# A change to a kernel

A Trainium2 kernel in raw Bass. Each change is traced through the code before it is run; then its result is given, and at the end why.

## The inputs

The reference program's inputs, by name, type and shape:

~~~text
x: float32 [16, 256, 256]
ctx_1024: float32 [16, 256, 256]
mask_BxS2_bk0: bool [16, 256]
mask_1x1xSxS2_ik0: int32 [1, 1, 256, 256]
g_xattn: float32 [4]
g_ffn: float32 [4]
L0_xattn_ln_x_g: float32 [256]
L0_xattn_ln_x_b: float32 [256]
L0_xattn_ln_l_g: float32 [256]
L0_xattn_ln_l_b: float32 [256]
L0_xattn_Wq: float32 [256, 1024]
L0_xattn_Wkv: float32 [256, 2048]
L0_xattn_Wout: float32 [1024, 256]
L0_xattn_ln_o_g: float32 [256]
L0_xattn_ln_o_b: float32 [256]
L0_ffn_Wq: float32 [256, 256]
L0_ffn_bq: float32 [256]
L0_ffn_Wk: float32 [256, 256]
L0_ffn_bk: float32 [256]
L0_ffn_Wv: float32 [256, 256]
L0_ffn_bv: float32 [256]
L0_ffn_Wp: float32 [256, 256]
L0_ffn_bp: float32 [256]
L0_ffn_Wr: float32 [15, 256]
L0_ffn_br: float32 [15]
L0_ffn_Ws: float32 [2, 256]
L0_ffn_bs: float32 [2]
L0_ffn_temperature: float32 [16, 1, 1]
L0_ffn_query_embedding: float32 [16, 1, 16]
L1_xattn_W_out: float32 [256, 256]
L1_xattn_b_out: float32 [256]
L1_ffn_gate_w: float32 [256, 32]
L1_ffn_shared_gate_w: float32 [256, 512]
L1_ffn_shared_up_w: float32 [256, 512]
L1_ffn_shared_down_w: float32 [512, 256]
L1_ffn_routed_gate_w: float32 [32, 256, 512]
L1_ffn_routed_up_w: float32 [32, 256, 512]
L1_ffn_routed_down_w: float32 [32, 512, 256]
L2_xattn_w_sim: float32 [768]
L2_xattn_b_sim: float32 [1]
L2_xattn_W_qv: float32 [1024, 256]
L2_xattn_b_qv: float32 [256]
L2_ffn_Win: float32 [256, 64]
L2_ffn_bin_: float32 [64]
L2_ffn_W1: float32 [64, 16]
L2_ffn_b1: float32 [64, 16]
L2_ffn_W2: float32 [64, 16]
L2_ffn_b2: float32 [64]
L2_ffn_Wout: float32 [64, 256]
L2_ffn_bout: float32 [256]
L3_xattn_w_out: float32 [256, 256]
L3_xattn_b_out: float32 [256]
L3_ffn_router_w: float32 [32, 256]
L3_ffn_router_bias: float32 [32]
L3_ffn_gate_w: float32 [32, 128, 256]
L3_ffn_up_w: float32 [32, 128, 256]
L3_ffn_down_w: float32 [32, 256, 128]
L3_ffn_sgate_w: float32 [512, 256]
L3_ffn_sup_w: float32 [512, 256]
L3_ffn_sdown_w: float32 [256, 512]
~~~

## The kernel

This version passes the check below. Parts that the changes do not touch are left out, as marked.

~~~python
from contextlib import ExitStack
import concourse.bass as bass
from concourse import mybir
P = 128
F32 = mybir.dt.float32
BF16 = mybir.dt.bfloat16
F16 = mybir.dt.float16
I32 = mybir.dt.int32
U32 = mybir.dt.uint32
U8 = mybir.dt.uint8
ALU = mybir.AluOpType
ACT = mybir.ActivationFunctionType
# ... lines 13 to 57 left out
def build(nc, a, out, B, stages):
# ... lines 59 to 62 left out
    with top:
# ... lines 64 to 75 left out
        ring = top.enter_context(nc.psum_tensor("ring", [P, RING, 1024], F32))
# ... lines 77 to 79 left out
        earlier = sb(top, "earlier", [P, P], BF16)
# ... lines 81 to 172 left out
        def on(b):
            return 0 <= b < B
# ... lines 175 to 180 left out
        if "A" in stages:
            with ExitStack() as ph:
# ... lines 183 to 261 left out
                n_order, v_order = [], []
# ... lines 263 to 272 left out
                for i in range(B + 2):
                    f, c0 = i - 1, i - 2
                    v_order += [("c", "av", c0, 0), ("c", "av", c0, 1), ("c", "HT", c0), ("cp", c0)] * on(c0)
                    v_order += [("fxT", f), ("fq", f), ("fv", f)] * on(f)
                    v_order += [("eT", c0), ("lg", c0), ("rk", c0)] * on(c0)
                    v_order += [("f", "av", f, 0), ("f", "av", f, 1), ("f", "HT", f), ("gate", f), ("fp", f)] * on(f)
                with Stage() as ctx:
                    wr = Rotation(w_order, 3, [sem(ctx, f"a_w_full{i}") for i in range(3)], [sem(ctx, f"a_w_taken{i}") for i in range(3)])
                    nr = Rotation(n_order, 2, [sem(ctx, f"a_n_full{i}") for i in range(2)], [sem(ctx, f"a_n_taken{i}") for i in range(2)])
                    vr = Rotation(v_order, 1, [sem(ctx, "a_v_full")], [sem(ctx, "a_v_taken")])
# ... lines 283 to 350 left out
                    def _(sp):
# ... lines 352 to 368 left out
                        for i in range(B + 2):
# ... lines 370 to 381 left out
                            if on(c0):
                                vr.wait_taken(sp, ("eT", c0))
# ... lines 384 to 386 left out
                            if on(i - 1):
                                nr.wait_full(sp, ("f", "T", i - 1, 7))
                                sp.dma_start(k_t[:], a["ctx_keys"][i - 1]).then_inc(c_keys_loaded, 16)
                                vr.wait_full(sp, ("f", "av", i - 1, 1))
# ... lines 391 to 450 left out
                    def _(pe):
# ... lines 452 to 631 left out
                        def values_out(k, b, g):
                            name = (k, "av", b, g // 2)
# ... lines 634 to 650 left out
                        def turn_out(k, b):
                            nr.wait_room(pe, (k, "O", b))
                            vr.wait_taken(pe, (k, "av", b, 1))
# ... lines 654 to 660 left out
                        def e_turn(b):
                            pe.wait_ge(e_ready, b + 1)
                            vr.wait_room(pe, ("eT", b))
                            turn_tiles(("eT", b), heads)
                        def e_logits(b):
                            vr.wait_taken(pe, ("eT", b))
# ... lines 667 to 674 left out
                        def beside(i, p):
# ... lines 676 to 731 left out
                            if on(c0):
                                if p == 17:
                                    e_turn(c0)
# ... lines 735 to 803 left out
                    def _(act):
# ... lines 805 to 860 left out
                        def narrow_exps(k, b, tiles):
                            for i in tiles:
# ... lines 863 to 866 left out
                                elif i // 2 == 3:
                                    vr.wait_full(act, (k, "av", b, 0))
                                act.activation(probs[:, i % 4, :, :, :].rearrange("p j k n -> p (j k n)"), nslot(name), ACT.Exp,
                                               scale=HD ** -0.5 if k == "c" else 1.0).then_inc(nr.taken(name), 1)
                        def values_out(k, b, n):
                            name = (k, "av", b, n)
# ... lines 873 to 884 left out
                        def beside(i, p):
                            f, c0 = i - 1, i - 2
                            if on(c0):
# ... lines 888 to 896 left out
                                if p == 18:
                                    copy_tiles(("eT", c0), heads_t[:])
# ... lines 899 to 1721 left out
        if "C" in stages:
            with ExitStack() as ph:
# ... lines 1724 to 1770 left out
                o_t = sb(ph, "c_o_t", [P, 4, 256])
                k_t = [sb(ph, f"c_k_t{i}", [P, 4, 256]) for i in range(3)]
                probs = sb(ph, "c_probs", [P, 4, 2, 2, 256])
                spare = rb.chosen[:].rearrange("p k t e -> p (k t e)").bitcast(F32)
                junk = [spare[:, 0:256], spare[:, 256:512], ws[:, 3840:4096], sb(ph, "c_junk", [P, 256])[:]]
                x_e = [last_rows, routed, ws[:, 3072:3072 + 2 * (D + 8)].rearrange("p (t d) -> p t d", t=2)]
                hidden = probs[:].rearrange("p s j k n -> p (s j k n)").rearrange("p (s i n) -> p s i n", s=2, i=4)
                s_tanh = queries_t[:].rearrange("p s g n -> p (s g n)").rearrange("p (s n) -> p s n", s=4)
                units, first_group = [], T // 4 - LEAD
                for g in range(first_group, T // 4 + 1):
                    for n in range(4):
                        if g < T // 4:
                            units += [("sg", 4 * g + n), ("su", 4 * g + n)]
                        if g > first_group:
                            units += [("dn", 4 * (g - 1) + n)]
                places = [(-4, 7)] * 7 + [(-3, q) for q in range(1, 8)] + [(-2, q) for q in range(1, 8)] + [(-1, q) for q in range(1, 5)]
                fill = {}
                for n, name in enumerate(units):
                    fill.setdefault(places[len(places) * n // len(units)], []).append(name)
                def filled(i, q):
                    return fill.get((i, q), [])
                def pairs_filled(first, last):
                    return [("sgu", name[1]) for place in sorted(fill) if first <= place <= last for name in fill[place] if name[0] == "sg"]
                x_order, f_order, s_order, t_order = [], [], [], []
                g_order = pairs_filled((-4, 0), (-3, 7)) + [("mask",)] + pairs_filled((-2, 0), (-1, 7))
                v_order = [("dn", t // 2) for t in range(4 * first_group, T, 2)]
                for i in range(-4, B + 4):
# ... lines 1798 to 1804 stand in the diff
                    x_order += [(n, b) for n in ("cN", "simc", "sim", "best", "AT", "hq", "bcol", "hbar", "qv")]
                with Stage() as ctx:
                    xr = Rotation(x_order, 2, [sem(ctx, f"c_x_full{i}") for i in range(2)], [sem(ctx, f"c_x_taken{i}") for i in range(2)])
                    fr = Rotation(f_order, 1, [sem(ctx, "c_f_full")], [sem(ctx, "c_f_taken")])
                    gr = Rotation(g_order, 2, [sem(ctx, f"c_g_full{i}") for i in range(2)], [sem(ctx, f"c_g_taken{i}") for i in range(2)])
                    sr = Rotation(s_order, 1, [sem(ctx, "c_s_full")], [sem(ctx, "c_s_taken")])
                    tr = Rotation(t_order, 1, [sem(ctx, "c_t_full")], [sem(ctx, "c_t_taken")])
                    vr = Rotation(v_order, 1, [sem(ctx, "c_v_full")], [sem(ctx, "c_v_taken")])
                    context_loaded = [sem(ctx, f"c_context_loaded{i}") for i in range(2)]
                    linked = sem(ctx, "c_linked")
                    x_asked, x_given = sem(ctx, "c_x_root_asked"), sem(ctx, "c_x_root_given")
                    f_asked, f_given = sem(ctx, "c_f_root_asked"), sem(ctx, "c_f_root_given")
                    n_asked, n_given = sem(ctx, "c_n_root_asked"), sem(ctx, "c_n_root_given")
                    x_normed = sem(ctx, "c_x_normed_ready")
                    x_shifted = sem(ctx, "c_x_queries_shifted")
                    x_max = sem(ctx, "c_x_max_ready")
                    x_divided = sem(ctx, "c_x_weights_divided")
                    x_best_max = sem(ctx, "c_x_best_max_ready")
                    x_soft = sem(ctx, "c_x_soft_ready")
                    x_folded = sem(ctx, "c_x_feats_folded")
                    f_ready = sem(ctx, "c_f_normed_ready")
                    f_hidden_ready = sem(ctx, "c_f_hidden_ready")
                    turned_loaded = sem(ctx, "c_turned_context_loaded")
                    keys_loaded = [sem(ctx, f"c_keys_loaded{i}") for i in range(3)]
                    values_loaded = [sem(ctx, f"c_values_loaded{i}") for i in range(2)]
                    y_gathered = [sem(ctx, f"c_y_gathered{i}") for i in range(2)]
                    e_asked, e_given = sem(ctx, "c_e_root_asked"), sem(ctx, "c_e_root_given")
# ... lines 1832 to 1849 left out
                    next_out_full = sem(ctx, "c_next_out_full")
# ... lines 1851 to 1875 left out
                    def _(sp):
# ... lines 1877 to 1895 left out
                        for i in range(-3, B + 4):
# ... lines 1897 to 1903 left out
                            if on(i - 2) and on(i):
                                vr.wait_full(sp, ("av", i - 2, 1))
# ... lines 1906 to 1912 left out
                            if on(i - 3):
                                vr.wait_taken(sp, ("eT", i - 3))
# ... lines 1915 to 1923 left out
                    def _(pool):
# ... lines 1925 to 1931 left out
                        def step(i, s):
                            if on(i):
                                sr.wait_full(pool, ("S", i, s))
                            elif on(i - 1):
                                tr.wait_full(pool, ("T", i - 1, s))
                        def scatter(b, m):
                            if 0 <= b < B - 2:
                                pool.wait_ge(e_placed, b + 1)
                                scatter_rows(pool, b, m % 2, m // 2, x_e[b % 3], e_scattered[b % 3])
                        for t in range(2):
                            gather(0, t)
                        pool.memset(q_pads[:], 0.0).then_inc(made, 1)
                        pool.tensor_copy(ident_bf[:], ident[:]).then_inc(made, 1)
                        pool.iota(places_of_tokens[:], [[P, 2], [2 * P, 4]], base=rd.NB * P, channel_multiplier=1,
                                  allow_small_or_imprecise_dtypes=True).then_inc(made, 1)
                        for i in range(-4, B + 4):
                            if on(i + 2):
                                root(f_norm, f_asked, f_given, i + 2)
                            step(i, 0)
                            scatter(i - 5, 4)
                            step(i, 1)
                            scatter(i - 5, 5)
                            if on(i + 1):
                                root(n_norm, n_asked, n_given, i + 1)
                            step(i, 2)
                            scatter(i - 5, 6)
                            step(i, 3)
# ... lines 1959 to 1964 stand in the diff
                            if on(i + 5):
                                gather(i + 5, 0)
# ... lines 1967 to 1977 stand in the diff
                    @block.tensor
                    def _(pe):
                        def shared(i, q):
                            for name in filled(i, q):
                                if name[0] == "dn":
                                    t = name[1]
                                    g, m, full = t // 4, t // 4 - first_group, ("dn", t // 2)
                                    if t % 4 == 0:
                                        for n in range(4):
                                            gr.wait_taken(pe, ("sgu", 4 * g + n))
                                    if t % 2 == 0:
                                        vr.wait_room(pe, full)
                                    for n in range(4):
                                        ins = pe.matmul(vbank[:, 256 * (t % 2):256 * (t % 2) + 256], hidden[:, m % 2, n, P * (t % 4):P * (t % 4) + P],
                                                        ws[:, 2048 + D * n:2048 + D * n + D], start=(n == 0), stop=(n == 3), skip_group_check=True)
                                    if t % 2 == 1:
                                        ins.then_inc(vr.full(full), 1)
                                else:
                                    g, n, j, full = name[1] // 4, name[1] % 4, int(name[0] == "su"), ("sgu", name[1])
                                    m = g - first_group
                                    if j == 0:
                                        gr.wait_room(pe, full)
                                    for c in range(C):
                                        w0 = 1024 * j + 512 * c + P * n
                                        ins = pe.matmul(gslot(full)[:, 512 * j:512 * j + 512], ws[:, w0:w0 + P], xt[m % 2][:, c, :],
                                                        start=(c == 0), stop=(c == C - 1), skip_group_check=True)
                                    if j == 1:
# ... lines 2005 to 2131 left out
                        def next_in(n):
                            if n == 0:
                                pe.wait_ge(next_loaded, 48)
                                sr.wait_taken(pe, ("S", B - 1, 7))
                            if n == 1:
                                xr.wait_taken(pe, ("hbar", B - 1))
                                xr.wait_taken(pe, ("qv", B - 1))
                            if n >= 2:
                                pe.wait_ge(next_in_taken, n - 1)
                            for j in range(2):
                                for c in range(C):
                                    w0 = 1024 * j + 512 * c + P * n
                                    ins = pe.matmul(ring[:, 2 * (n % 2), 512 * j:512 * j + 512], ws[:, w0:w0 + P], xt[0][:, c, :],
                                                    start=(c == 0), stop=(c == C - 1), skip_group_check=True)
                            ins.then_inc(next_in_full, 1)
                        def next_out(t):
                            if t == 0:
                                tr.wait_taken(pe, ("O", B - 1))
                                pe.wait_ge(next_in_taken, 4)
                            for n in range(4):
                                ins = pe.matmul(tbank[:, 256 * t:256 * t + 256], hidden[:, 0, n, P * t:P * t + P], ws[:, 2048 + D * n:2048 + D * n + D],
                                                start=(n == 0), stop=(n == 3), skip_group_check=True)
                            ins.then_inc(next_out_full, 1)
# ... lines 2155 to 2184 left out
                        def n_values_out(b, g):
                            name = ("av", b, g // 2)
# ... lines 2187 to 2201 left out
                        def n_turn_out(b):
                            tr.wait_room(pe, ("O", b))
                            vr.wait_taken(pe, ("av", b, 1))
# ... lines 2205 to 2222 left out
                        def e_turn(b):
                            pe.wait_ge(e_ready, b + 1)
                            vr.wait_room(pe, ("eT", b))
                            for c in range(C):
                                for t in range(2):
                                    ins = pe.transpose(vbank[:, 256 * c + P * t:256 * c + P * t + P], x_e[b % 3][:, t, c * P:(c + 1) * P], ident[:])
                            ins.then_inc(vr.full(("eT", b)), 1)
                        def e_logits(b):
                            vr.wait_taken(pe, ("eT", b))
# ... lines 2232 to 2241 left out
                        for i in range(-4, B + 4):
                            sn, tn, done, e1, e2 = i, i - 1, i - 2, i - 3, i - 4
# ... lines 2244 to 2254 left out
                            if on(x2):
                                x_project(x2, 0)
                            if on(done):
                                n_values_out(done, 3)
                            if i == B + 1:
                                next_in(0)
                            if on(sn):
                                n_queries_in(sn)
                            if on(tn):
                                n_queries_again(tn)
                            if on(x2):
                                x_project(x2, 1)
                            fill(i, 4)
                            if on(done):
                                n_turn_out(done)
                            if i == B + 1:
                                next_in(1)
                            if on(sn):
                                n_scores(sn, 0, None, None)
                            if on(x1):
                                x_turn(x1)
                            if on(f2):
                                f_out(f2)
                            fill(i, 6)
                            if on(sn) or on(tn):
                                n_scores(sn if on(sn) else None, 1, tn if on(tn) else None, 0)
# ... lines 2281 to 2288 stand in the diff
                            if on(f2):
                                f_project(f2)
                            if on(sn) or on(tn):
                                n_scores(sn if on(sn) else None, 2, tn if on(tn) else None, 1)
                            if on(e2):
                                e_count(e2)
                            if on(x1):
                                x_sim(x1)
                            shared(i, 2)
                            fill(i, 6)
# ... lines 2299 to 2308 stand in the diff
                                x_best(x1)
                            shared(i, 3)
                            if on(sn) or on(tn):
                                n_scores(sn if on(sn) else None, 4, tn if on(tn) else None, 3)
                            if on(tn):
                                n_values_out(tn, 0)
                            if on(f1):
                                f_turn(f1)
                            if on(x1):
                                x_weights(x1)
                            shared(i, 4)
                            if on(sn) or on(tn):
                                n_scores(sn if on(sn) else None, 5, tn if on(tn) else None, 4)
                            if on(tn):
                                n_values_out(tn, 1)
                            if on(f1):
                                f_in(f1)
                            if on(x1):
                                x_columns(x1)
                                x_hat(x1)
# ... lines 2329 to 2340 stand in the diff
                            if on(tn):
                                n_values_out(tn, 2)
                            fill(i, 6 * (not on(tn)))
                            if on(e1):
# ... lines 2345 to 2352 stand in the diff
                        def e_turn(b):
                            vr.wait_full(act, ("eT", b))
                            if b >= 1:
                                act.wait_ge(e_turned_stored, 16 * b)
                            act.activation(e_t[:].rearrange("p c n -> p (c n)"), vbank, ACT.Copy).then_inc(vr.taken(("eT", b)), 1)
                        def e_exps(b):
                            act.wait_ge(e_topped, 2 * b + 2)
                            for t in range(2):
                                act.activation(rd.exps[:, t, 8:8 + EXPERTS], rd.logits[:, t, :], ACT.Exp, bias=rd.sums[:, 0, t:t + 1],
                                               accum_out=rd.sums[:, 1, t:t + 1])
                                ins = act.activation(rd.exps[:, t, 0:8], rd.top[:, t, :], ACT.Exp, bias=rd.sums[:, 0, t:t + 1])
                            ins.then_inc(e_expped, 1)
                        def halves(bank):
                            return bank.rearrange("p (c n) -> p c n", c=2)
                        def x_turn(b):
                            xr.wait_full(act, ("cN", b))
                            act.activation(feats[:, 0:2, :], halves(xbank(("cN", b))), ACT.Copy).then_inc(xr.taken(("cN", b)), 1)
                        def x_exps(b):
                            act.wait_ge(x_max, b + 1)
                            for t in range(2):
                                ins = act.activation(attn[:, t, :], xbank(("sim", b))[:, 256 * t:256 * t + 256], ACT.Exp,
                                                     bias=cols[:, t:t + 1], accum_out=cols[:, 2 + t:3 + t])
                            ins.then_inc(xr.taken(("sim", b)), 1)
                        def x_best(b):
                            act.wait_ge(x_best_max, b + 1)
                            act.activation(srow[:, 0, :], xbank(("best", b))[:, 0:256], ACT.Exp, bias=sums[:, 0:1],
                                           accum_out=sums[:, 1:2]).then_inc(xr.taken(("best", b)), 1)
# ... lines 2380 to 2408 left out
                        def n_exps(b, s):
                            name, g = ("T", b, s), s // 2
                            tr.wait_full(act, name)
                            if g >= 2 or b >= 1:
                                if g % 2 == 0:
                                    act.wait_ge(weights_used, 2 * b + g // 2)
                                else:
                                    vr.wait_full(act, ("av", b, 0) if g == 3 else ("av", b - 1, 1))
                            act.activation(probs[:, s % 4, :, :, :].rearrange("p j k n -> p (j k n)"), tbank, ACT.Exp,
                                           scale=D ** -0.5).then_inc(tr.taken(name), 1)
                        def n_values_out(b, n):
                            vr.wait_full(act, ("av", b, n))
                            act.activation(o_t[:, 2 * n:2 * n + 2, :].rearrange("p g n -> p (g n)"), vbank, ACT.Copy).then_inc(vr.taken(("av", b, n)), 1)
# ... lines 2422 to 2430 left out
                        def next_tanh(n):
                            act.wait_ge(next_in_full, n + 1)
                            act.activation(s_tanh[:, n, :], ring[:, 2 * (n % 2), 0:512], ACT.Tanh, scale=0.5).then_inc(next_tanh_ready, 1)
                        def n_turn_heads(b):
                            vr.wait_full(act, ("HT", b))
                            act.activation(heads_t[:], halves(vbank), ACT.Copy).then_inc(vr.taken(("HT", b)), 1)
                        for i in range(-4, B + 4):
                            sn, tn, done, e1, e2 = i, i - 1, i - 2, i - 3, i - 4
                            f2, x2, f1, x1 = i + 1, i + 2, i + 2, i + 3
                            if i == -2:
                                act.wait_ge(loaded, 16 * len(loads))
                            if on(sn):
                                n_queries_in(sn)
                            if on(done):
                                n_values_out(done, 1)
                            if on(tn):
                                n_queries_again(tn)
                            if on(e2):
                                e_exps(e2)
                            if on(x1):
                                x_turn(x1)
                            if on(f2):
                                f_out(f2)
                            if on(tn):
                                n_exps(tn, 0)
                            if i == B + 1:
                                next_tanh(0)
                            if on(done):
# ... lines 2459 to 2467 stand in the diff
                            if on(x1):
                                x_exps(x1)
                            shared_tanh(i, 2)
                            if on(tn):
                                n_exps(tn, 2)
                            shared_tanh(i, 3)
                            if on(tn):
                                n_exps(tn, 3)
                            if on(f1):
                                f_turn(f1)
                            if on(x1):
                                x_best(x1)
                                x_weights(x1)
                            shared_tanh(i, 4)
                            if on(tn):
                                n_exps(tn, 4)
                                n_values_out(tn, 0)
                            if on(f1):
                                f_in(f1)
                            if on(x1):
                                x_columns(x1)
                                x_hat(x1)
                            shared_tanh(i, 5)
                            if on(tn):
# ... lines 2492 to 2499 stand in the diff
                            if on(tn):
                                n_exps(tn, 6)
                            if on(f1):
                                f_hidden(f1, 2)
                            if on(tn):
                                n_exps(tn, 7)
                            if on(f1):
                                f_hidden(f1, 3)
                            shared_tanh(i, 7)
                    @block.vector
                    def _(dve):
                        link = chain(dve, linked)
                        def xb(b, t):
                            return x_all[:, 2 * b + t, :]
                        def norm_ask(norm, asked, b):
                            for t in range(2):
                                ins = dve.bn_stats(norm[0][:, t, :], xb(b, t))
                            link(ins)
                            for t in range(2):
                                ins = dve.bn_aggr(norm[1][:, t, :], norm[0][:, t, :])
                            link(ins)
                            dve.tensor_scalar(norm[2][:], norm[1][:, 0:2, 1], EPS, None, ALU.add).then_inc(asked, 1)
                        def norm_give(norm, given, b, dst):
                            dve.wait_ge(given, b + 1)
                            for t in range(2):
                                ins = dve.tensor_scalar(dst(t), xb(b, t), norm[1][:, t, 0:1], norm[3][:, t:t + 1], ALU.subtract, ALU.mult)
                            return ins
# ... lines 2527 to 2621 left out
                            dve.tensor_scalar(x_e[b % 3][:, :, D + 4:D + 8], places_of_tokens[:], float(8 * P * b), None, ALU.add)
                            route_rank(dve, link, rd, b)
                            dve.scalar_tensor_tensor(out=rd.slots[:, :, 2 * b:2 * b + 2], in0=rd.choice[:], scalar=float(T * P),
                                                     in1=rd.rank[:, :, 2 * b:2 * b + 2], op0=ALU.mult, op1=ALU.add).then_inc(e_placed, 1)
                        def e_logits(b):
                            if b >= 1:
                                dve.wait_ge(e_expped, b)
                            fr.wait_full(dve, ("lg", b))
                            route_logits(dve, link, rd, fbank, fr.taken(("lg", b)), fr.count(("lg", b)))
                        def e_shares(b):
                            dve.wait_ge(e_expped, b + 1)
                            link(dve.reciprocal(rd.sums[:, 2, :], rd.sums[:, 1, :]))
                            link(dve.tensor_tensor(rd.exps[:, :, 0:4], rd.exps[:, :, 0:4], rd.sums[:, 2, :].unsqueeze(2).to_broadcast([P, 2, 4]), ALU.mult))
                            link(dve.tensor_reduce(rd.sums[:, 3, :], rd.exps[:, :, 0:4], AX.X, ALU.add))
                            link(dve.tensor_scalar(rd.sums[:, 4, :], rd.sums[:, 3, :], 1e-12, None, ALU.max))
                            link(dve.reciprocal(rd.sums[:, 5, :], rd.sums[:, 4, :]))
                            link(dve.tensor_tensor(rd.shares[:, :, 2 * b:2 * b + 2].rearrange("p k t -> p t k"), rd.exps[:, :, 0:4],
                                                   rd.sums[:, 5, :].unsqueeze(2).to_broadcast([P, 2, 4]), ALU.mult))
                        def n_add(b):
                            vr.wait_full(dve, ("cp", b))
                            add_out(b, vbank, gates[:, 3:4], vr.taken(("cp", b)))
                        def next_hidden(n):
                            bank = ring[:, 2 * (n % 2), :]
                            dve.wait_ge(next_tanh_ready, n + 1)
                            dve.scalar_tensor_tensor(out=hidden[:, 0, n, :], in0=s_tanh[:, n, :], scalar=1.0, in1=bank[:, 0:512],
                                                     op0=ALU.add, op1=ALU.mult).then_inc(next_linked, 1)
                            dve.wait_ge(next_linked, n + 1)
                            dve.scalar_tensor_tensor(out=hidden[:, 0, n, :], in0=hidden[:, 0, n, :], scalar=0.5, in1=bank[:, 512:1024],
                                                     op0=ALU.mult, op1=ALU.mult).then_inc(next_in_taken, 1)
                        def next_add(t):
                            dve.wait_ge(next_out_full, t + 1)
                            dve.scalar_tensor_tensor(out=x_all[:, t, :], in0=tbank[:, 256 * t:256 * t + 256], scalar=gates[:, 7:8], in1=x_all[:, t, :],
                                                     op0=ALU.mult, op1=ALU.add)
                        def shared_taken(i, *qs):
                            for q in qs:
                                for name in filled(i, q):
                                    if name[0] == "su":
                                        full, g, n = ("sgu", name[1]), name[1] // 4 - first_group, name[1] % 4
                                        h = hidden[:, g % 2, n, :]
                                        dve.wait_ge(s_turned, 4 * g + n + 1)
                                        if g >= 2:
                                            vr.wait_full(dve, ("dn", (name[1] // 4 - 2) * 2 + 1))
                                        link(dve.scalar_tensor_tensor(out=h, in0=s_tanh[:, (4 * g + n) % 4, :], scalar=1.0, in1=gslot(full)[:, 0:512],
                                                                      op0=ALU.add, op1=ALU.mult))
                                        dve.scalar_tensor_tensor(out=h, in0=h, scalar=0.5, in1=gslot(full)[:, 512:1024],
                                                                 op0=ALU.mult, op1=ALU.mult).then_inc(gr.taken(full), 1)
                                    if name[0] == "dn" and name[1] % 2:
                                        full = ("dn", name[1] // 2)
                                        vr.wait_full(dve, full)
                                        for t in range(2):
                                            ins = dve.scalar_tensor_tensor(out=x_all[:, name[1] - 1 + t, :], in0=vbank[:, 256 * t:256 * t + 256],
                                                                           scalar=gates[:, 5:6], in1=x_all[:, name[1] - 1 + t, :],
                                                                           op0=ALU.mult, op1=ALU.add)
                                        ins.then_inc(vr.taken(full), 1)
                                        vr.wait_taken(dve, full)
                        def constants():
                            dve.wait_ge(x_loaded, 16 * len(x_loads))
                            for i, g in enumerate((2, 6, 3)):
                                ins = dve.tensor_scalar(rows[:, i, :], rows[:, i, :], gates[:, g:g + 1], None, ALU.mult)
                            link(ins)
                        def mask_in():
# ... lines 2683 to 2688 left out
                        for i in range(-4, B + 4):
                            sn, tn, done, e1, e2 = i, i - 1, i - 2, i - 3, i - 4
                            f2, x2, f1, x1 = i + 1, i + 2, i + 2, i + 3
                            if i == -3:
                                constants()
                            if i == -2:
                                mask_in()
                                mask_turned()
                            if i == -1:
                                dve.wait_ge(made, 3)
                            if on(x2):
                                x_add(x2)
                                norm_ask(f_norm, f_asked, f1)
                            if on(done):
                                n_heads(done)
                            if on(sn):
                                n_maxima(sn, 0)
                            if on(x1):
                                x_shift(x1)
                            if on(f1):
                                norm_give(f_norm, f_given, f1, lambda t: f_normed[:, t, :]).then_inc(f_ready, 1)
                            if on(sn):
                                n_maxima(sn, 1)
                            if i == B + 1:
                                next_hidden(0)
                            shared_taken(i, 1)
                            if on(f2):
                                f_add(f2)
                                norm_ask(n_norm, n_asked, f2)
                            if on(sn):
                                n_maxima(sn, 2)
# ... lines 2720 to 2728 stand in the diff
                            if on(sn):
                                n_maxima(sn, 3)
                            if on(done):
                                n_add(done)
                            if on(x1):
                                x_divide(x1)
                            shared_taken(i, 3)
                            if on(sn):
                                n_maxima(sn, 4)
                            if on(done):
                                vr.wait_taken(dve, ("cp", done))
                                norm_ask(rd.norm, e_asked, done)
                            if on(x1):
                                x_best(x1)
                            shared_taken(i, 4)
                            if on(sn):
                                n_maxima(sn, 5)
                            if on(x1):
                                x_soften(x1)
                            if on(x1 + 1):
                                y_add(x1 + 1)
                                norm_ask(x_norm, x_asked, x1 + 1)
# ... lines 2751 to 2758 stand in the diff
                                x_products(x1)
                                x_fold(x1)
                            shared_taken(i, 6)
                            if on(sn):
                                n_maxima(sn, 7)
                            if on(f2):
                                n_apply(f2)
                            if on(x1 + 1):
                                x_apply(x1 + 1)
                            if on(e2):
                                e_shares(e2)
                            if on(e1):
                                e_logits(e1)
                                route_choose(dve, link, rd, e1, e_topped, e_chosen)
                                dve.tensor_scalar(rd.sums[:, 0, :], rd.top[:, :, 0], -1.0, None, ALU.mult).then_inc(e_topped, 1)
                            if on(x1):
                                add_bias(x1, 0)
                            if on(f1):
# ... lines 2777 to 2782 stand in the diff
                            shared_taken(i, 7)
        def last_layer(r, gate, w_experts):
            K, NB, E, G, HW = r.K, r.NB, EXPERTS, T // 4, P
            WG, XB, YB, FIRST, EARLY, RES = 2 * C * HW, 8, 8, 1, 3, 8
            moved = r.chosen[:].rearrange("p k t e -> p (k t e)").bitcast(F32).rearrange("p (s d) -> p s d", s=YB)
            next_last_rows = ws[:, 3072:3072 + 2 * (D + 8)].rearrange("p (t d) -> p t d", t=2)
            late_sil = ws[:, 3072:4096].rearrange("p (s n) -> p s n", s=2)
            early_sil = r.chosen[:].rearrange("p k t e -> p (k t e)").bitcast(F32)[:, 0:1024].rearrange("p (s n) -> p s n", s=2)
            cells_of = cells.rearrange("(n p) d -> n p d", p=P)
            results = nc.dram_tensor("d_placed_results", ((NB + K * T) * P, D), F32, kind="Internal").ap()
            with ExitStack() as ph:
                def s_(name, shape, dt=F32):
                    return sb(ph, f"d_{name}", shape, dt)
                hidden = s_("hidden", [P, 2, 4, 512])
                padded = s_("padded", [P, 3, E])
                padded_i = s_("padded_i", [P, 2, E], I32)
                scan_ones = s_("scan_ones", [P, E])
                starts = s_("starts", [P, 2])
                passed = s_("passed", [P, 2, E])
                skipped = s_("skipped", [P, 2, E])
                blockf = s_("blockf", [P, 2])
                block_e = s_("block_e", [P, 2])
                block_cell = s_("block_cell", [P, 3, 2])
                block_expert = s_("block_expert", [P, 2], I32)
                block_row = s_("block_row", [P, 2], I32)
                ones32 = s_("ones32", [P, P])
                match = s_("match", [P, 2, 4, K])
# ... lines 2810 to 3206 left out
    B = arrays["x"].shape[0]
# ... lines 3208 to 3213 left out
~~~

## The check

Each version is built for the chip and then run in the instruction-level simulator with its race detector on. The run must end, and the outputs must be finite and agree with the reference within bounds. A version can fail by a data race, a semaphore race, a deadlock, NaN or inf, wrong values, a read of memory that it has not written, or a refusal by the build. The simulator fills memory that was never written with NaN and refuses most reads of bytes that still belong to an earlier tile.

## Change 1, to the kernel above

~~~diff
--- before.py
+++ after.py
@@ -1798,7 +1798,7 @@
                     f_order += [("g", i + 1), ("fo", i + 1)] * on(i + 1) + [("rk", i - 4)] * on(i - 4)
                     f_order += [("gT", i + 2), ("s", i + 2)] * on(i + 2) + [("lg", i - 3)] * on(i - 3)
                     v_order += [("HT", i - 2), ("cp", i - 2)] * on(i - 2) + [("av", i - 1, 0)] * on(i - 1)
-                    v_order += [("eT", i - 3)] * on(i - 3) + [("av", i - 1, 1)] * on(i - 1)
+                    v_order += [("eT", i - 3)] * (on(i - 3) and i - 3 < B - 1) + [("av", i - 1, 1)] * on(i - 1) + [("eT", B - 1)] * (i == B + 1)
                     s_order += ([("Q", i)] + [("S", i, s) for s in range(8)]) * on(i)
                     t_order += [("Q2", i - 1)] * on(i - 1) + [("O", i - 2)] * on(i - 2) + [("T", i - 1, s) for s in range(8)] * on(i - 1)
                 for b in range(B):
@@ -1959,6 +1959,9 @@
                             scatter(i - 5, 7)
                             step(i, 4)
                             scatter(i - 4, 0)
+                            if i == B + 1:
+                                scatter(i - 4, 1)
+                                scatter(i - 4, 2)
                             if on(i - 2):
                                 root(rd.norm, e_asked, e_given, i - 2)
                             step(i, 5)
@@ -1967,11 +1970,13 @@
                             if on(i + 4):
                                 root(x_norm, x_asked, x_given, i + 4)
                             step(i, 6)
-                            scatter(i - 4, 1)
+                            if i != B + 1:
+                                scatter(i - 4, 1)
                             if on(i + 5):
                                 gather(i + 5, 1)
                             step(i, 7)
-                            scatter(i - 4, 2)
+                            if i != B + 1:
+                                scatter(i - 4, 2)
                             scatter(i - 4, 3)
                         for j in range(3):
                             pool.wait_ge(e_scattered[j], 16 * 2 * rd.K * ((B - 3 - j) // 3 + 1))
@@ -2281,8 +2286,6 @@
                             fill(i, 4 * (not on(tn)))
                             if on(done):
                                 n_turn_heads(done)
-                            if i == B + 1:
-                                next_in(2)
                             shared(i, 1)
                             if on(x1):
                                 x_row_sim(x1)
@@ -2299,10 +2302,7 @@
                             if on(done):
                                 n_project(done)
                             if i == B + 1:
-                                next_in(3)
-                            if i == B + 2:
-                                next_out(0)
-                                next_out(1)
+                                next_in(2)
                             if on(sn) or on(tn):
                                 n_scores(sn if on(sn) else None, 3, tn if on(tn) else None, 2)
                             if on(x1):
@@ -2329,12 +2329,10 @@
                             shared(i, 5)
                             if on(sn) or on(tn):
                                 n_scores(sn if on(sn) else None, 6, tn if on(tn) else None, 5)
-                            if on(e1):
+                            if on(e1) and e1 < B - 1:
                                 e_turn(e1)
                             if on(x1):
                                 x_mean(x1)
-                            if i == B + 2:
-                                next_out(2)
                             shared(i, 6)
                             if on(sn) or on(tn):
                                 n_scores(sn if on(sn) else None, 7, tn if on(tn) else None, 6)
@@ -2345,8 +2343,12 @@
                                 e_logits(e1)
                             if on(tn):
                                 n_scores(None, None, tn, 7)
-                            if i == B + 2:
-                                next_out(3)
+                            if i == B + 1:
+                                next_in(3)
+                                e_turn(B - 1)
+                            if i == B + 3:
+                                for t in range(4):
+                                    next_out(t)
                             shared(i, 7)
                     @block.scalar
                     def _(act):
@@ -2459,9 +2461,6 @@
                                 n_turn_heads(done)
                             if i == B + 1:
                                 next_tanh(1)
-                                next_tanh(2)
-                            if i == B + 2:
-                                next_tanh(3)
                             shared_tanh(i, 1)
                             if on(tn):
                                 n_exps(tn, 1)
@@ -2492,8 +2491,12 @@
                                 n_exps(tn, 5)
                             if on(f1):
                                 f_hidden(f1, 0)
-                            if on(e1):
+                            if on(e1) and e1 < B - 1:
                                 e_turn(e1)
+                            if i == B + 1:
+                                next_tanh(2)
+                                next_tanh(3)
+                                e_turn(B - 1)
                             if on(f1):
                                 f_hidden(f1, 1)
                             shared_tanh(i, 6)
@@ -2720,9 +2723,8 @@
                             if on(e2):
                                 e_count_taken(e2)
                                 e_rank(e2)
-                            if i == B + 2:
-                                next_hidden(2)
-                                next_hidden(3)
+                            if i == B + 1:
+                                next_hidden(1)
                             if on(x1):
                                 x_maxima(x1)
                             shared_taken(i, 2)
@@ -2751,8 +2753,6 @@
                             shared_taken(i, 5)
                             if on(done):
                                 e_apply(done)
-                            if i == B + 1:
-                                next_hidden(1)
                             if on(sn):
                                 n_maxima(sn, 6)
                             if on(x1):
@@ -2777,6 +2777,9 @@
                                 add_bias(f1, 1)
                             if on(f2):
                                 add_bias(f2, 2)
+                            if i == B + 2:
+                                next_hidden(2)
+                                next_hidden(3)
                             if i == B + 3:
                                 for t in range(4):
                                     next_add(t)
~~~

### Trace

1. The hunks in order.
 - `v_order`: `("eT", B-1)` moves from trip B+2 to the end of trip B+1 (one `vbank` slot).
 - Pool: `scatter(i-4, 1)` and `scatter(i-4, 2)` go before `root(rd.norm, ...)` at i = B+1 (`x_e`, `e_scattered`, `e_placed`).
 - PE: `next_in(2)` and `next_in(3)` come later in trip B+1 (`ring` 0 and 2). `e_turn(B-1)` goes to the end of B+1. All `next_out` go to the end of B+3 (`tbank`).
 - ACT: `next_tanh(2)`, `next_tanh(3)` and `e_turn(B-1)` go late in B+1 (`s_tanh`, `e_t`).
 - DVE: `next_hidden(1)` comes earlier in B+1, and `next_hidden(2)` and `next_hidden(3)` go to the end of B+2 (`hidden`, `ring`).

2. Rotation order on `vr`. At i = B+1 the list gives HT(B-1), cp(B-1), eT(B-2), eT(B-1). PE issues `n_turn_heads(done)`, `n_project(done)`, `e_turn(e1)` with e1 = B-2 < B-1, then `e_turn(B-1)`. ACT takes HT, then eT(B-2), then eT(B-1), and DVE takes cp. At i = B+2, e1 = B-1, and the guard `e1 < B - 1` stops a second turn on both engines. The order matches, with each name once.

3. Can `e_turn(B-1)` on PE get its input in trip B+1? It waits `e_ready >= B`. The supply is `e_apply(done)` with done = B-1, on DVE in trip B+1. That needs the root of `rd.norm`, asked by `norm_ask(rd.norm, e_asked, done)` after `n_add(done)`, and Pool's `root(..., i - 2)` in the same trip. Neither needs anything after PE's `e_turn(B-1)`. No cycle arises.

4. Pool. The moved scatters have b = B-3, which passes `b < B - 2`, and they wait `e_placed >= B-2`. That count comes from `e_rank(e2)`, e2 = B-3, on DVE in trip B+1 before `n_maxima(sn, 3)`. `scatter(i-4, 0)` just above already makes the same wait. Each scatter is still issued once, so the final counts on `e_scattered` hold. Closed.

5. Is `e_t` overwritten by `e_turn(B-1)` while still read? Readers are the SP store and PE `e_logits(B-2)`. ACT waits `act.wait_ge(e_turned_stored, 16 * b)`, which is 16(B-1), reached by the store of B-2. SP follows `vr.wait_taken(sp, ("eT", i - 3))` in trip B+1 with i-3 = B-2. On PE, `e_logits(e1)` for B-2 stands before `e_turn(B-1)`. The Trainium skill's page on TensorE says matmuls start and complete in program order, so the full increment of eT(B-1) follows those reads. This also closes.

6. The `next_in` chain by counts. `next_in(2)` waits `next_in_taken >= 1`, from `next_hidden(0)` in DVE trip B+1. It rewrites ring slot 0. `next_in(3)` waits 2, from `next_hidden(1)`, now after `e_rank(e2)` in trip B+1. `next_hidden(1)` waits `next_tanh_ready >= 2`, from `next_tanh(1)` following `next_in(1)`; none of these waits on `next_in(2)`. ACT's `next_tanh(3)` comes after `e_turn(B-2)`, so PE's `e_logits(B-2)` is served before PE reaches `next_in(3)`. ACT reaches `e_turn(B-1)` after both tanhs, and PE issues the turn after `next_in(3)`. No deadlock here.

7. DVE `next_hidden(2)` and `next_hidden(3)` at the end of B+2. Before them DVE needs PE's `e_logits(B-1)` of trip B+2, and PE in B+2 no longer waits for `next_in_taken`. Count 4 is reached, and `next_out(0)` in B+3 waits for it. `hidden[:, 0]` aliases `probs` slots 0 and 1. Their last readers, `n_values_out` group 2 of B-1, were issued in trip B, ahead of `next_in(0)`, so `next_in_full` covers them. Where `fill` writes is left out.

8. `next_out` and `next_add`. `next_out(t)` writes `tbank[:, 256 * t:256 * t + 256]` and each t ends with `ins.then_inc(next_out_full, 1)`. `n_exps` reads all of `tbank` into 2·2·256 = 1024 values, so `tbank` is 1024 fp32, two 2 KiB banks. t = 0 and 1 share the first (bytes 0-1023 and 1024-2047); t = 2 and 3 share the second.

9. What kept PE and DVE apart in these banks before? PE issued `next_out(0..3)` in trip B+2. DVE runs `next_add` at the end of B+3, after `e_count_taken(B-1)` and `e_rank(B-1)`, fed by PE's `e_count(B-1)` in trip B+3, later in PE order than `next_out(3)`. So that wait implied all four outputs were complete.

10. Does it still? PE now issues `for t in range(4): next_out(t)` at the end of B+3, after `e_count(B-1)`. The only remaining link is `dve.wait_ge(next_out_full, t + 1)`. For t = 0 it passes at value 1, after the fourth matmul of `next_out(0)`. `next_out(1)` then runs four matmuls into columns 256-511 with no wait, while `next_add(0)` may read columns 0-255 of that bank on all 128 partitions. Likewise `next_add(2)` waits for 3 and reads the second bank beside `next_out(3)`.

11. Do disjoint columns save it? The Trainium skill's page on PSUM says a TensorE write and a VectorE read in one bank and quadrant at once collide even at disjoint columns, and calls for guarding by bank. By contrast `("dn", ...)` increments only at t % 2 == 1. Could a DVE wait in B+3 cover it? `e_shares(B-1)` waits on `e_expped`, from ACT work independent of `next_out`. Printed lines show none that covers it. DVE may in practice arrive late after its ranking chain, but nothing orders that.

12. Weighing: the rotation, `e_t` and the `ring` chain hold. The one fault found is the pair `next_out(1)` / `next_add(0)` in the first bank of `tbank`, repeated in the second. It has no ordering edge, so the forecast is a PSUM bank conflict reported as a data race; the doubt is whether DVE's timing hides it.

Verdict before the run: it fails with a data race (chance of passing: 24 in 100).

### Result

The version failed with a data race.

~~~text
PsumBankConflict: PSUM bank conflict (core 0): DVE READ(ring) and the earlier PE WRITE(ring) both use PSUM bank 2, partitions 0-31, and nothing orders them: the earlier instruction is PE instruction #15447 and engine DVE is only synchronized with PE instructions through #15443.
Prior Instruction I-36229 :  PE Matmult out=[dt.float32@ring_set+1280:[[3072, 128], [1, 256]]] in=[dt.float32@shared_w_set+2816:[[4096, 128], [1, 256]], dt.float32@c_probs_set+1664:[[4096, 128], [1, 128]]] start_tensor_calc=False stop_tensor_calc=True tile_size=(128, 128) tile_position=(0, 0)  update:S[c_next_out_full]++1
Current Instruction I-40530 : DVE TensorScalarPtr wait:S[c_next_out_full]>=1 out=[dt.float32@x_all_set:[[8192, 128], [1, 256]]] in=[dt.float32@ring_set+1024:[[3072, 128], [1, 256]], dt.float32@gates_set+7:[[8, 128], [1, 1]], dt.float32@x_all_set:[[8192, 128], [1, 256]]] op0=AluOpType.mult reverse0=False op1=AluOpType.add reverse1=False apply_transpose=False is_tensor_scalar_addr=False is_scalar_tensor_tensor=True is_tensor_tensor_scan=False negate_second_output=False 
~~~

## Trying a fix

Step 10 found it. `ring_set+1280` is `next_out(1)` on PE; `ring_set+1024`, waiting `S[c_next_out_full]>=1`, is `next_add(0)` on DVE. Both use PSUM bank 2. `next_add(2)` beside `next_out(3)` is the same slip, so each add must wait for its bank's last output.

~~~diff
--- before.py
+++ after.py
@@ -2653,5 +2653,5 @@
                                                      op0=ALU.mult, op1=ALU.mult).then_inc(next_in_taken, 1)
                         def next_add(t):
-                            dve.wait_ge(next_out_full, t + 1)
+                            dve.wait_ge(next_out_full, 2 * (t // 2) + 2)
                             dve.scalar_tensor_tensor(out=x_all[:, t, :], in0=tbank[:, 256 * t:256 * t + 256], scalar=gates[:, 7:8], in1=x_all[:, t, :],
                                                      op0=ALU.mult, op1=ALU.add)
~~~

The waits become 2, 2, 4 and 4, so PE has finished a bank of `tbank` before DVE reads it. The increments total 4 and no `next_out` waits for a `next_add`, so no deadlock arises. Later PE writes go to the other bank, and their increments follow the counted ones in PE order. What remains is a second fault after the first adds, in left-out lines; that weighs little. Chance of passing: 90 in 100.

The patched version passed the check.

The pass confirms that waiting for counts 2 and 4 orders both pairs of `next_add` behind their banks' writers; the patched version was not run on a chip. It cures the fault and keeps every move of the change. It gives up the overlap of `next_add(0)` with `next_out(1)`, and of `next_add(2)` with `next_out(3)`, while the first bank's adds may still run beside the second bank's matmuls.

## Why change 1 failed

The rule is the one on the Trainium skill's PSUM page: a TensorE write and a VectorE read are to be ordered per bank and quadrant, even at disjoint columns. Before the change PE issued all four outputs in trip B+2, ahead of its `e_count(B-1)`. DVE's `e_count_taken(e2)` in trip B+3 likely carried that order to `next_add`; its body is left out. On a chip an overlap raises `PSUM_COLLISION` and can return wrong data; the chip was not run.

The trace in hindsight. The forecast was right, and by the real cause. Steps 8, 10 and 11 decided it: the bank arithmetic, the moved loop with a wait met at 1, and the rule for disjoint columns. The message names only the first bank's pair; the second, also named in step 10, follows from the same code, and the patched version orders it by waiting for 4. Steps 5 and 9 rested partly on left-out bodies (the SP store; `e_count` and `e_count_taken`). The doubt in step 12, that DVE's timing might hide the conflict, is settled for this check: it tests ordering, not arrival time. The pass of the patched version, with only the wait altered, clears the moved `eT` slot, the scatters and the `next_in` chain in the simulator, though no run tested any of them alone.

To carry over. When matmul groups that share a PSUM bank are moved next to or past the work whose waits covered them, check that some wait still orders the reader against every write to that bank in the same quadrants, not just the write of its own columns.
